# A change to a kernel

A Trainium2 kernel in raw Bass. Each change is traced through the code before it is run; then its result is given, and at the end why.

## The inputs

From the reference program:

~~~python
kernel_name = 'mk_xattn_ffn_d1_seqx_r2_4e2d91'
~~~

The reference program's inputs, by name, type and shape:

~~~text
x: float32 [8, 512, 2048]
ctx_4096: float32 [8, 512, 2048]
L0_xattn_Wt: float32 [512, 512]
L0_xattn_Wp: float32 [512, 512]
L0_xattn_Wg: float32 [512, 512]
L0_xattn_Wz: float32 [512, 64]
L0_xattn_gn_w: float32 [512]
L0_xattn_gn_b: float32 [512]
L0_ffn_up: float32 [16, 128, 512]
L0_ffn_down: float32 [16, 512, 128]
L0_ffn_perm: int32 [2048]
~~~

## The kernel

This version passes the check below. Parts that the changes do not touch are left out, as marked.

~~~python
from collections import Counter, defaultdict
from contextlib import ExitStack
import concourse.bass as bass
from concourse import mybir
F32 = mybir.dt.float32
F32R = mybir.dt.float32r
I32 = mybir.dt.int32
U32 = mybir.dt.uint32
ALU = mybir.AluOpType
ACT = mybir.ActivationFunctionType
AXIS = mybir.AxisListType
B = 8
C = 512
D = 2048
P = 128
NT = C // P
# ... lines 17 to 21 left out
NRAW = 3
NFB = 6
TURN = [(15.9, 19.0, 22.3, 25.5)] + [(13.5, 17.7, 22.8, 30.65)] + [(13.5, 17.7, 22.2, 27.8)] * 5
SBT = 5
# ... lines 26 to 31 stand in the diff
S_LOAD = (-13, -10, -7, -2.8, -1, 3.2, 4.8, 6.8)
YHEADS = {1: (8, 9), 2: (4, 5, 6, 7)}
S_FIRST = ((-5.9, -4.9, -3.9, -2.9), (-9.9, -7.9, -5.9, -3.9))
S_LATE = {4: 2.55, 5: 2.8, 6: 3.3, 7: 4.4}
def units(i):
# ... lines 37 to 40 left out
    half = [8 * (i % 2) + h for h in range(8)]
    if i == 2:
        half = half[6:] + half[:6]
    ws = [(h, [i - 2, i - 1]) for h in half]
    if i == B - 1:
        rest = [8 * ((i + 1) % 2) + h for h in range(8)]
# ... lines 47 to 53 stand in the diff
        self.at = {}
    def up(self, signal, *key, sem=None, by=1):
        sem = sem or signal
        assert (signal, *key) not in self.at, (signal, key)
        self.n[sem] += by
        self.at[(signal, *key)] = (sem, self.n[sem])
        return (sem, self.n[sem])
    def dma(self, signal, *key, sem=None, count=1):
        return self.up(signal, *key, sem=sem, by=16 * count)
def plan():
    n = Counts()
    at, order, free, slot = n.at, [], {}, {}
# ... lines 66 to 68 left out
    def put(t, stage, *a):
        tasks.append((t, len(tasks), stage, a))
    def take(*buffers):
        return [t for k in buffers for t in held.pop(k, [])]
    def give(token, *buffers):
        for k in buffers:
            held[k].append(token)
    def ring(what, size):
        k = nxt[what] % size
        nxt[what] += 1
        return k
    def banks(k):
        return ("PP", k, 0), ("PP", k, 1)
# ... lines 82 to 166 left out
        n.dma("sb", i, sem="sbt")
# ... lines 168 to 200 left out
        for ot in range(NT + 1):
            n.up("mvy", i, ot)
        order.append(("aggr_y", i))
    def load_wph(i):
        free["wphl", i] = take(("HX",))
        n.dma("wphl", i)
        order.append(("load_wph", i))
    def load_wpl(i):
        u = parts(i)[1]
        free["wpll", i] = take(("R", u, 0), ("R", u, 1))
        n.dma("wpll", i)
        order.append(("load_wpl", i))
# ... lines 213 to 223 stand in the diff
        if ot == blocks(i) - 1:
            u = parts(i)[1]
            give(t, ("HX",), ("R", 0, 0), ("R", 0, 1))
            give(t, *([("R", u, 0), ("R", u, 1)] if i else [("G", 0), ("G", 1)]))
        order.append(("v_mm", i, ot))
    def v_att(i, ot):
        if ot == 0:
            free["att", i] = take(("att",))
# ... lines 232 to 283 stand in the diff
    def g_bank(i):
        return (3, 1) if i == 0 else (1, 1)
    def g_mean_mm(i):
        free["gm", i] = take(("PP", *g_bank(i)))
        give(n.up("gmm", i, 0), ("att",), *([("half",)] if i >= LOCAL else []))
        order.append(("g_mean_mm", i))
    def g_mean(i):
# ... lines 291 to 293 left out
    def g_var_mm(i):
        n.up("gmm", i, 1)
        order.append(("g_var_mm", i))
    def g_var_a(i):
# ... lines 298 to 300 left out
    def g_root(i):
# ... lines 302 to 304 left out
    def g_var_b(i):
# ... lines 306 to 310 left out
    def mean_x1(i):
# ... lines 312 to 360 left out
    def xln2(i, ct, half=None):
# ... lines 362 to 385 left out
    def load_raw(h):
        sem = f"rh{h}" if h in YHEADS[1] + YHEADS[2] else f"rw{h % 2}"
# ... lines 388 to 487 left out
        for pr in range(2):
# ... lines 489 to 506 left out
    for pr in range(2):
        put(10.5 + 0.1 * pr, fold_hi, pr)
        put(10.7 + 0.1 * pr, fold_lo, pr)
    for k, h in enumerate((10, 11, 12, 13, 14, 15, 0, 1, 2, 3)):
        t = 17 + 1.8 * k
        put(t, load_raw, h)
# ... lines 513 to 519 stand in the diff
    kept = []
    for i in range(B):
        s0 = base[i]
        nb = blocks(i)
        local = i >= LOCAL
        y0, v0, f0 = s0 + 16, s0 + 32, s0 + 32 + nb
        first = i == 0
# ... lines 527 to 542 left out
        for q in range(NQ):
            for ct in range(NT):
                t = s0 + 6 + 2.1 * ct + 0.4 * q + (1.9 if ct == 3 else 0)
                t = 10.4 + 1.4 * ct + 0.22 * q if first else s0 + 11 + 2.1 * ct + 0.5 * q if i == 1 else t
                put(t, bn_x, i, ct, q)
        if first:
            for ct in range(NT):
                put(5.4 + 1.7 * ct, load_x, i, ct)
        put(y0 + 2.2 + late, aggr_x, i)
# ... lines 552 to 558 stand in the diff
        for q, t in enumerate((y0 - 1, y0 + 1.2, y0 + 2.6, y0 + 4.6)):
            for ct in range(NT):
                put(t + 0.25 * ct + late, row_c, i, q, ct)
                put(y0 - 1.5 + 2.4 * q + 0.5 * ct + 2 * late, add_c, i, q, ct)
        put(y0 + 5.8 + late, sum_c, i)
        put(y0 + 5.9 + late, store_sum, i)
        put(y0 + (7.1 if local else 7.6 + late), spread_sum, i)
        for c1 in range(NT):
# ... lines 567 to 588 stand in the diff
            for pr in range(2):
                t = y0 + 4 * q + 2 * pr + (3 if (i, q, pr) == (2, 3, 0) else 2)
# ... lines 591 to 593 left out
        if i:
            put(s0 + 12.5 if i > LOCAL else y0 + 1, load_wph, i)
            put(y0 + 12.1, load_wpl, i)
        for ot in range(nb):
# ... lines 598 to 618 stand in the diff
        put(e + 0.9, shift_x1, i)
        put(e + 1.8, turn_sd, i)
        put(e + 1.9, store_sd, i)
        put(f0 + 43 if last else f0 + 29.5 if i == 0 else e + 5, spread_sd, i)
        for ct in range(NT):
            for half in range(2 if last else 0):
                put(e + 1.1 + 1.5 * (4 * half + ct), xln2, i, ct, half)
# ... lines 626 to 677 left out
    for t, _, stage, a in sorted(tasks, key=lambda t: t[:2]):
# ... lines 679 to 682 left out
class Passed:
    def __init__(self, engine, sems):
        self.engine, self.sems, self.seen = engine, sems, {}
    def wait_ge(self, sem, value):
        if self.seen.get(sem, 0) < value:
            self.seen[sem] = value
            self.engine.wait_ge(self.sems[sem], value)
# ... lines 690 to 692 left out
def build_in(nc, ctx, x, cx, xT, cT, Wt, WpT, Wg, WpS, WgS, WzT, gnw, gnb, up, down, perm, outs):
    def sb(name, shape, dt=F32):
        return ctx.enter_context(nc.sbuf_tensor(name, shape, dt))
    def f32(ap):
        return ap.bitcast(F32)
    order, at, free, slot, total = plan()
    S = {name: ctx.enter_context(nc.semaphore("s_" + name)) for name in total}
    PP = [ctx.enter_context(nc.psum_tensor(f"PP{k}", [P, 2, 512], F32)) for k in range(4)]
# ... lines 701 to 703 left out
    HX = sb("HX", [P, 4, 512], F32R)
    RAW = [sb(f"RAW{k}", [P, 4, 512]) for k in range(NRAW)]
    WC = sb("WC", [P, 2, NT, C], F32R)
    WW = [sb(f"WW{k}", [P, 4, 512], F32R) for k in range(2)]
    GG = sb("GG", [P, 4, 512], F32R)
    G = [GG[:, 2 * k:2 * k + 2, :] for k in range(2)]
    FB = sb("FB", [P, NFB, 512])
    SMM = sb("SMM", [P, 4, 512])
    SM = [SMM[:, 2 * k:2 * k + 2, :].rearrange("p a n -> p (a n)").rearrange("p (r k c) -> p k r c", r=4, k=2)
# ... lines 713 to 721 stand in the diff
    half = sb("half", [P, 2, NT])
    bn1 = sb("bn1", [P, NT, NQ * 6])
# ... lines 724 to 730 left out
    rs = sb("rs", [P, 3, NT])
# ... lines 732 to 741 left out
    gm = sb("gm", [P, 2, NT])
    sm = sb("sm", [P, 6, NT])
# ... lines 744 to 750 stand in the diff
    def cols(k):
        return slice(k * W, (k + 1) * W)
    def part(k):
        return slice(k * P, (k + 1) * P)
    def raw_tile(h):
        name, k = slot["rw", h][0]
        return FB[:, k:k + 2, :] if name == "FB" else RAW[k][:, 2 * (h % 2):2 * (h % 2) + 2, :]
    def s_bank(c1):
        return PP[c1 // 2][:, c1 % 2, :]
# ... lines 760 to 764 left out
    def h_tile(f, p, lo):
        name, *k = slot["h", f, p]
        if name == "HX":
            return HX[:, 2 * lo:2 * lo + 2, :]
        return R[k[0]][:, 4 * k[1] + 2 * lo:4 * k[1] + 2 * lo + 2, :]
    def rows_of(f):
        return FB[:, slot["fb", f], :]
    def w_tile(w):
# ... lines 773 to 780 stand in the diff
        name, k = slot["tb", i, q][0]
        t = FB[:, 0:4, :] if name == "FB" else SMM[:] if name == "SM" else RAW[k][:]
# ... lines 783 to 789 left out
    def tensor(eng):
        pe = Passed(eng, S)
        for stage, *a in order:
# ... lines 793 to 833 left out
            elif stage == "v_mm":
# ... lines 835 to 837 left out
                pe.wait_ge(*(at["wphl", i] if i else at["wph",]))
                pe.wait_ge(*at["sevh", i, NT - 1])
                for j, l in enumerate((HX, wpl_unit(i))):
                    if j:
                        pe.wait_ge(*(at["wpll", i] if i else at["wpl",]))
                    for c1 in range(NT):
                        eng.matmul(s_bank(ot), l[:, c1, part(ot)], R[0][:, c1, :], start=(c1 == 0 and j == 0),
                                   stop=False)
                pe.wait_ge(*at["sevl", i, NT - 1])
                for c1 in range(NT):
                    t = eng.matmul(s_bank(ot), HX[:, c1, part(ot)], R[0][:, 4 + c1, :], start=False,
# ... lines 849 to 863 stand in the diff
                for t in free["gm", i]:
                    pe.wait_ge(*t)
                pe.wait_ge(*at["avg", 3])
                pe.wait_ge(*at["mvy", i, NT])
# ... lines 868 to 875 stand in the diff
                pe.wait_ge(*at["gst", i, "sum"])
                eng.matmul(g_bank(i)[:, 8:12], avg[:], sm[:, 2, :], start=True, stop=True).then_inc(S["gmm"], 1)
# ... lines 878 to 883 left out
                g, wt, pp = G[f % 2], w_tile(w), PP[slot["up", f, p]]
# ... lines 885 to 908 left out
    def scalar(eng):
        act = Passed(eng, S)
        for stage, *a in order:
            if stage == "fold_hi":
                pr = a[0]
# ... lines 914 to 929 stand in the diff
                eng.copy(HX[:], RAW[slot["wp"]][:]).then_inc(S["wph"], 1)
            elif stage == "s_hi":
# ... lines 932 to 936 left out
            elif stage == "y_hi":
# ... lines 938 to 941 left out
                eng.copy(R[slot["y", i, q]][:, 0:4, :], RAW[slot["c", i, q]][:]).then_inc(S["yhi"], 1)
            elif stage == "row_c":
# ... lines 944 to 950 left out
                eng.activation(FB[:, CJ, :], RAW[slot["c", i, q]][:, ct, :], ACT.Identity, scale=1.0,
                               accum_out=sxc[:, ct, q:q + 1]).then_inc(S["cs"], 1)
            elif stage == "y_ev":
# ... lines 954 to 957 left out
                eng.copy(Z[:, 2 * pr:2 * pr + 2, cols(q)], PP[2 + pr][:]).then_inc(S["yev"], 1)
            elif stage == "s_evh":
                i, c1 = a
                act.wait_ge(*at["sfix", i, c1])
                act.wait_ge(*at["rs1", i])
                if c1 == 0:
                    for t in free["sev", i]:
# ... lines 965 to 970 stand in the diff
                cs = slice(hf * 1024, (hf + 1) * 1024)
                act.wait_ge(*at["nm1", i, 1])
# ... lines 973 to 982 left out
                eng.activation(junk, Z[:, ct, cs], ACT.Square, bias=nm1[:, 1, ct:ct + 1], scale=1.0,
                               accum_out=sq[:, ct, hf:hf + 1]).then_inc(S["sq"], 1)
            elif stage == "xln2":
                i, ct, half = a
# ... lines 987 to 990 left out
                eng.activation(Z[:, ct, cs], Z[:, ct, cs], ACT.Identity, bias=nm2[:, ct:ct + 1],
                               scale=rs[:, 1, ct:ct + 1]).then_inc(S["xln2"], 1)
            elif stage == "g_hi":
# ... lines 994 to 997 left out
                eng.copy(G[f % 2][:, 0, :], rows_of(f)).then_inc(S["ghi"], 1)
# ... lines 999 to 1006 left out
    def vector(eng):
        dve = Passed(eng, S)
        for stage, *a in order:
            if stage == "constants":
                eng.memset(half[:, 0, :], -0.5).then_inc(S["half"], 1)
                eng.memset(half[:, 1, :], 0.5).then_inc(S["half"], 1)
# ... lines 1013 to 1016 left out
                eng.memset(every[:], 1.0 / 64).then_inc(S["avg"], 1)
                eng.memset(colc[:], 0.0).then_inc(S["zero"], 1)
# ... lines 1019 to 1026 stand in the diff
                eng.tensor_tensor(GG[:, 2:4, :], FB[:, 4:6, :], f32(HX[:, 2:4, :]),
                                  ALU.subtract).then_inc(S["abl"], 1)
            elif stage == "s_dot":
# ... lines 1030 to 1049 stand in the diff
                dve.wait_ge(*at["wch", pr])
                eng.tensor_tensor(WC[:, 1, 2 * pr:2 * pr + 2, :], PP[2 + pr][:],
                                  f32(WC[:, 0, 2 * pr:2 * pr + 2, :]), ALU.subtract).then_inc(S["wcl"], 1)
# ... lines 1053 to 1056 left out
            elif stage == "aggr_x":
# ... lines 1058 to 1066 left out
                eng.tensor_scalar(nmu[:], mv1[:, :, 0], -1.0, None, ALU.mult).then_inc(S["nmu"], 1)
# ... lines 1068 to 1078 left out
            elif stage == "add_c" and a[0] == 0:
# ... lines 1080 to 1082 left out
                eng.tensor_tensor(X[:, ct, cols(q)], X[:, ct, cols(q)], RAW[slot["c", i, q]][:, ct, :],
                                  ALU.add).then_inc(S["xc"], 1)
            elif stage == "sum_c":
# ... lines 1086 to 1093 left out
                eng.tensor_reduce(colc[:, 0:NT], sxc[:], AXIS.X, ALU.add).then_inc(S["sst"], 1)
# ... lines 1095 to 1098 left out
                eng.scalar_tensor_tensor(out=scol[:], in0=mv1[:, :, 0], scalar=float(D), in1=colc[:, 0:NT],
                                         op0=ALU.mult, op1=ALU.add).then_inc(S["sst"], 1)
            elif stage == "s_fix":
# ... lines 1102 to 1105 left out
                bank = s_bank(c1)
                eng.scalar_tensor_tensor(out=bank, in0=FB[:, SBT, :],
                                         scalar=nmu[:, c1:c1 + 1], in1=bank, op0=ALU.mult,
                                         op1=ALU.add).then_inc(S["sfix"], 1)
            elif stage == "s_evl":
                i, c1 = a
                dve.wait_ge(*at["sevh", i, c1])
                eng.scalar_tensor_tensor(out=R[0][:, 4 + c1, :], in0=s_bank(c1), scalar=rs[:, 0, c1:c1 + 1],
                                         in1=f32(R[0][:, c1, :]), op0=ALU.mult,
                                         op1=ALU.subtract).then_inc(S["sevl"], 1)
            elif stage == "bn_y":
                i, q, ot = a
# ... lines 1118 to 1130 left out
            elif stage == "v_att":
                i, ot = a
                dve.wait_ge(*at["vmm", i, ot])
                dve.wait_ge(*at["wg", i])
# ... lines 1135 to 1141 stand in the diff
                i = a[0]
                gst = S["gst"]
                dve.wait_ge(*at["gmm", i, 0])
# ... lines 1145 to 1152 stand in the diff
                dve.wait_ge(*at["gst", i, "square"])
                eng.tensor_tensor(sm[:, 2, :], sm[:, 1, :], mvy[:, :, 1], ALU.add).then_inc(gst, 1)
                if i >= LOCAL:
                    dve.wait_ge(*at["gst", i, "high"])
                eng.tensor_scalar(sm[:, 3, :], gm[:, 0, :], 64.0, None, ALU.mult).then_inc(gst, 1)
            elif stage == "g_var_a":
                i = a[0]
                gst = S["gst"]
                dve.wait_ge(*at["gmm", i, 1])
                dve.wait_ge(*at["gst", i, "att"])
                eng.tensor_tensor(sm[:, 4, :], g_bank(i)[:, 8:12], sm[:, 3, :], ALU.mult).then_inc(gst, 1)
                dve.wait_ge(*at["gst", i, "va"])
                eng.tensor_tensor(sm[:, 4, :], sm[:, 4, :], sm[:, 3, :], ALU.mult).then_inc(gst, 1)
            elif stage == "g_var_b":
                i = a[0]
                gst = S["gst"]
                dve.wait_ge(*at["gpw", i, 1])
                eng.tensor_tensor(sm[:, 0, :], rs[:, 2, :], sm[:, 3, :], ALU.mult).then_inc(gst, 1)
                dve.wait_ge(*at["gst", i, "r"])
# ... lines 1172 to 1174 left out
                eng.tensor_tensor(sm[:, 5, :], sm[:, 0, :], gw[:], ALU.mult).then_inc(gst, 1)
                dve.wait_ge(*at["gst", i, "A"])
                eng.tensor_tensor(sm[:, 1, :], gm[:, 1, :], sm[:, 5, :], ALU.mult).then_inc(gst, 1)
                dve.wait_ge(*at["gst", i, "mA"])
# ... lines 1179 to 1181 left out
                eng.tensor_tensor(bc[:], gb[:], sm[:, 1, :], ALU.subtract).then_inc(gst, 1)
# ... lines 1183 to 1240 left out
                eng.tensor_tensor(h_tile(f, p, 1), PP[slot["up", f, p]][:], f32(h_tile(f, p, 0)),
                                  ALU.subtract).then_inc(S["hlo"], 1)
# ... lines 1243 to 1248 left out
    def gpsimd(eng):
        pool = Passed(eng, S)
        for stage, *a in order:
# ... lines 1252 to 1279 left out
            elif stage == "root_x":
# ... lines 1281 to 1287 left out
                eng.tensor_tensor(rs[:, 0, :], ve[:, 0, :], half[:, 0, :], ALU.pow).then_inc(S["rs1"], 1)
            elif stage == "root_x1":
                i = a[0]
                pool.wait_ge(*at["vr", i])
                eng.tensor_scalar(ve[:, 1, :], vr[:], 1.0 / D, EPS, ALU.mult, ALU.add).then_inc(S["rs2"], 1)
# ... lines 1293 to 1295 left out
                eng.tensor_tensor(rs[:, 1, :], ve[:, 1, :], half[:, 0, :], ALU.pow).then_inc(S["rs2"], 1)
# ... lines 1297 to 1299 left out
                eng.tensor_tensor(sd[:, 0, :], ve[:, 1, :], half[:, 1, :], ALU.pow).then_inc(S["rs2"], 1)
            elif stage == "g_root":
                i = a[0]
                pool.wait_ge(*at["gst", i, "vaa"])
                eng.tensor_scalar(ve[:, 2, :], sm[:, 4, :], EPS, None, ALU.add).then_inc(S["gpw"], 1)
                pool.wait_ge(*at["gpw", i, 0])
                eng.tensor_tensor(rs[:, 2, :], ve[:, 2, :], half[:, 0, :], ALU.pow).then_inc(S["gpw"], 1)
# ... lines 1307 to 1315 left out
            elif stage == "add_c" and a[0]:
                i, q, ct = a
                pool.wait_ge(*at["c", i, q])
                pool.wait_ge(*at["x", i, ct])
# ... lines 1320 to 1325 stand in the diff
                pool.wait_ge(*at["glo", f])
                pool.wait_ge(*at["sdmb", b])
                rows = rows_of(f).rearrange("p (r c) -> p r c", r=4)
                eng.tensor_tensor(rows, rows, SM[b % 2][:, 0],
                                  ALU.mult).then_inc(S["rmul"], 1)
                pool.wait_ge(*at["rmul", f])
                eng.tensor_tensor(rows, rows, SM[b % 2][:, 1],
                                  ALU.add).then_inc(S["radd"], 1)
# ... lines 1334 to 1338 left out
    def sync(eng):
        sp = Passed(eng, S)
        for stage, *a in order:
            if stage == "load_setup":
                eng.dma_start(Z[:, :, 0:C], Wt.rearrange("(t p) c -> p t c", p=P)).then_inc(S["wt"], 16)
                sp.wait_ge(*at["bd0",])
# ... lines 1345 to 1350 left out
            elif stage == "load_wp":
                for t in free["wp"]:
                    sp.wait_ge(*t)
                eng.dma_start(RAW[slot["wp"]][:], WpT.rearrange("(t p) o -> p t o", p=P)).then_inc(
# ... lines 1355 to 1360 left out
            elif stage == "load_s":
                i, j = a
                k = slot["s", i, j]
                for t in free["s", i, j]:
                    sp.wait_ge(*t)
                rows = slice(256 * j, 256 * (j + 1))
                if (i, j) == (0, 0):
                    for t, sem in enumerate((S["sfirst"], S[f"raw{k}"])):
                        for e, src in enumerate((xT, cT)):
                            eng.dma_start(RAW[k][:, 2 * e + t, :],
                                          src[i, rows, :].rearrange("(p t) c -> p t c", t=2)[:, t, :]).then_inc(sem, 16)
                    continue
                eng.dma_start(RAW[k][:, 0:2, :], xT[i, rows, :].rearrange("(p t) c -> p t c", t=2)).then_inc(
                    S[f"raw{k}"], 16)
                eng.dma_start(RAW[k][:, 2:4, :], cT[i, rows, :].rearrange("(p t) c -> p t c", t=2)).then_inc(
                    S[f"raw{k}"], 16)
            elif stage == "load_x":
                i, ct = a
                for t in free["x", i, ct]:
                    sp.wait_ge(*t)
                eng.dma_start(X[:, ct, :], x[i, part(ct), :]).then_inc(S[f"xin{ct}"], 16)
            elif stage == "load_c":
                i, q = a
                k = slot["c", i, q]
                for t in free["c", i, q]:
                    sp.wait_ge(*t)
                eng.dma_start(RAW[k][:], cx[i, :, cols(q)].rearrange("(t p) d -> p t d", p=P)).then_inc(
                    S[f"raw{k}"], 16)
            elif stage == "store_x":
                i, q = a
                sp.wait_ge(*at["tr", i, q, NT - 1])
                for r in range(4):
                    eng.dma_start(xg_rows(i, q, r), tb_part(i, q, r)).then_inc(S[f"xg{q}"], 16)
            elif stage == "load_wg":
# ... lines 1395 to 1416 stand in the diff
                for t in free["m", i, g]:
                    sp.wait_ge(*t)
                for pr in range(2):
                    sp.wait_ge(*at["mst", g, pr])
                eng.dma_start(RAW[k][:], m_d[g]).then_inc(S[f"raw{k}"], 16)
            elif stage == "load_wph":
                for t in free["wphl", a[0]]:
                    sp.wait_ge(*t)
                sp.wait_ge(*at["wpk",])
                nc1 = blocks(a[0]) * P
                eng.dma_start(f32(HX[:, :, 0:nc1]), wp_d[:, 0:4, 0:nc1]).then_inc(S["wphl"], 16)
            elif stage == "load_wpl":
                for t in free["wpll", a[0]]:
                    sp.wait_ge(*t)
                sp.wait_ge(*at["wpk",])
                nc1 = blocks(a[0]) * P
                eng.dma_start(f32(wpl_unit(a[0])[:, 0:4, 0:nc1]), wp_d[:, 4:8, 0:nc1]).then_inc(S["wpll"], 16)
            elif stage == "load_w":
                w, h, j = a
                for t in free["w", w, j]:
                    sp.wait_ge(*t)
                sp.wait_ge(*at["wk", h])
                eng.dma_start(f32(w_tile(w)[:, 2 * j:2 * j + 2, :]), w_d[h, :, 2 * j:2 * j + 2, :]).then_inc(
                    S[f"w{w if w in (2, 3) else w % 2}{j}"], 16)
            elif stage == "store_sum":
                i = a[0]
                sp.wait_ge(*at["sst", i, "row"])
# ... lines 1444 to 1446 left out
            elif stage == "spread_sum":
                i = a[0]
                sp.wait_ge(*at["vs", i])
                for t in free["sb", i]:
                    sp.wait_ge(*t)
                eng.dma_start(FB[:, SBT, :], vs_d[i].partition_broadcast(P)).then_inc(S["sbt"], 16)
            elif stage == "store_sd":
                i = a[0]
                sp.wait_ge(*at["tsd", i])
# ... lines 1456 to 1458 left out
            elif stage == "spread_sd":
                i = a[0]
                sp.wait_ge(*at["vq", i])
                for t in free["sm", i]:
                    sp.wait_ge(*t)
# ... lines 1464 to 1476 left out
def kernel(x, ctx_4096, L0_xattn_Wt, L0_xattn_Wp, L0_xattn_Wg, L0_xattn_Wz, L0_xattn_gn_w, L0_xattn_gn_b,
           L0_ffn_up, L0_ffn_down, L0_ffn_perm):
    import numpy as np
# ... lines 1480 to 1486 stand in the diff
        "Wt": L0_xattn_Wt, "WpT": np.asarray(L0_xattn_Wp).T, "Wg": L0_xattn_Wg,
        "WpS": twice(L0_xattn_Wp), "WgS": twice(L0_xattn_Wg),
        "WzT": np.asarray(L0_xattn_Wz).reshape(8, 64, 64).transpose(0, 2, 1),
# ... lines 1490 to 1496 stand in the diff
        arrays["in_" + name] = a
        args.append(nc.dram_tensor("in_" + name, a.shape, mybir.dt.from_np(a.dtype), kind="ExternalInput").ap())
    args.append([nc.dram_tensor(f"out_{b}", (2048, 512), F32, kind="ExternalOutput").ap() for b in range(8)])
    build(nc, *args)
    r = run_bass_kernel_spmd(nc, [arrays], core_ids=[0])
    out = np.stack([r.results[0][f"out_{b}"] for b in range(8)])
    out = out.reshape(8, 2048, 4, 4, 32).transpose(0, 3, 2, 4, 1)
    return np.ascontiguousarray(out.reshape(8, 512, 2048))
~~~

## The check

Each version is built for the chip and then run in the instruction-level simulator with its race detector on. The run must end, and the outputs must be finite and agree with the reference within bounds. A version can fail by a data race, a semaphore race, a deadlock, NaN or inf, wrong values, a read of memory that it has not written, or a refusal by the build. The simulator fills memory that was never written with NaN and refuses most reads of bytes that still belong to an earlier tile.

## Change 1, to the kernel above

~~~diff
--- before.py
+++ after.py
@@ -26,6 +26,8 @@
 CJ = 4
 UPS = (0, 2, 3)
 LOCAL = 3
+GP = (0, 1)
+GD = (2, 3)
 STAGE = {(0, 0): (0, 1), (0, 1): (2, 3), (1, 0): (4, 5), (1, 1): (0, 1)}
 S_EARLY = ([(-1 + 0.2 * dt, 0.5 + 0.2 * dt) for dt in range(4)],
            [(2.0, 2.5), (2.25, 2.75), (3.0, 3.25), (3.5, 3.75)])
@@ -47,7 +49,7 @@
         ws = ws[:1] + [(h, [i - 1]) for h in rest] + ws[1:] + [(h, [i]) for h in range(ND)]
     return ws
 def blocks(i):
-    return NT - 1 if i >= LOCAL else NT
+    return NT - 2 if i >= LOCAL else NT
 class Counts:
     def __init__(self):
         self.n = Counter()
@@ -213,11 +215,16 @@
     def load_wg(i):
         if i == 0:
             n.dma("wg", 0, sem="wg0")
-        else:
-            k = slot["wg", i] = slot["c", i, 3] if i < 3 else ring("raw", NRAW)
+        elif i < LOCAL:
+            k = slot["wg", i] = slot["c", i, 3]
             free["wg", i] = take(("raw", k))
             n.dma("wg", i, sem=f"raw{k}")
+        else:
+            n.dma("wg", i, sem="wgl")
         order.append(("load_wg", i))
+    def keep_wg():
+        n.dma("wgk", count=2)
+        order.append(("keep_wg",))
     def v_mm(i, ot):
         free["v", i, ot] = take(("PP", ot // 2, ot % 2))
         t = n.up("vmm", i, ot)
@@ -232,52 +239,72 @@
         t = n.up("att", i, ot)
         give(t, ("PP", ot // 2, ot % 2))
         if ot == blocks(i) - 1:
-            give(t, *([("raw", slot["wg", i])] if i else [("SM", 0), ("SM", 1)]))
+            give(t, *([("HX",)] if i >= LOCAL else [("raw", slot["wg", i])] if i else [("SM", 0), ("SM", 1)]))
         order.append(("v_att", i, ot))
-    def load_ab():
-        free["ab"] = take(*[("FB", k) for k in range(2, 6)])
-        n.dma("ab", count=2)
-        order.append(("load_ab",))
-    def ab_hi():
-        free["abh"] = take(("HX",))
-        n.up("abh")
-        order.append(("ab_hi",))
-    def ab_lo():
-        free["abl"] = take(("G", 0), ("G", 1))
+    def load_ab(r):
+        free["ab", r] = take(*[("FB", k) for k in range(2, 6)])
+        n.dma("ab", r, count=2)
+        order.append(("load_ab", r))
+    def ab_hi(r):
+        free["abh", r] = take(("HX",))
+        n.up("abh", r)
+        order.append(("ab_hi", r))
+    def ab_lo(r):
+        free["abl", r] = take(("G", 0), ("G", 1))
         for k in range(2):
-            t = n.up("abl", k)
+            t = n.up("abl", r, k)
         give(t, *[("FB", k) for k in range(2, 6)])
-        order.append(("ab_lo",))
-    def m_mm(g):
-        free["mm", g] = take(*banks(2), *banks(3))
-        t = n.up("mmm", g)
-        if g:
+        order.append(("ab_lo", r))
+    def m_mm(r, e):
+        free["mm", r, e] = take(*banks(2), *banks(3))
+        t = n.up("mmm", r, e)
+        if e:
             give(t, ("HX",), ("G", 0), ("G", 1))
-        order.append(("m_mm", g))
-    def m_ev(g, pr):
-        free["mst", g, pr] = take(*[("FB", k) for k in STAGE[g, pr]])
-        give(n.up("mev", g, pr), *banks(2 + pr))
-        order.append(("m_ev", g, pr))
-    def store_m(g, pr):
-        give(n.dma("mst", g, pr, sem=f"mst{g}{pr}"), *[("FB", k) for k in STAGE[g, pr]])
-        order.append(("store_m", g, pr))
+        order.append(("m_mm", r, e))
+    def m_ev(r, e, pr):
+        free["mst", r, e, pr] = take(*[("FB", k) for k in STAGE[e, pr]])
+        give(n.up("mev", r, e, pr), *banks(2 + pr))
+        order.append(("m_ev", r, e, pr))
+    def store_m(r, e, pr):
+        give(n.dma("mst", 2 * r + e, pr, sem=f"mst{e}{pr}"), *[("FB", k) for k in STAGE[e, pr]])
+        order.append(("store_m", r, e, pr))
     def load_m(i, g):
         k = slot["m", i, g] = ring("raw", NRAW)
         free["m", i, g] = take(("raw", k))
         n.dma("m", i, g, sem=f"raw{k}")
         order.append(("load_m", i, g))
     def s_dot(i, c1, g):
-        if (c1, g) == (0, 0):
+        if (c1, g) == (0, GD[0]):
             free["dot", i] = take(("dot",))
         t = n.up("dot", i, c1, g)
-        if g:
+        if g == GD[-1]:
             give(t, ("PP", c1 // 2, c1 % 2))
         if c1 == NT - 1:
             give(t, ("raw", slot["m", i, g]))
         order.append(("s_dot", i, c1, g))
+    def sums_free(i):
+        if ("half", i) not in free:
+            free["half", i] = take(("half",))
+    def s_cp(i, c1):
+        if c1 == 0:
+            free["sf", i] = take(("SF",))
+        t = n.up("scp", i, c1)
+        give(t, ("PP", c1 // 2, c1 % 2))
+        if c1 == NT - 1:
+            give(t, ("rs1",))
+        order.append(("s_cp", i, c1))
+    def s_mul(i, g, c1):
+        t = n.up("smul", i, g, c1)
+        if (g, c1) == (GP[-1], NT - 1):
+            give(t, ("SF",))
+        order.append(("s_mul", i, g, c1))
+    def s_acc(i, g):
+        sums_free(i)
+        give(n.up("sacc", i, g), ("raw", slot["m", i, g]))
+        order.append(("s_acc", i, g))
     def dot_sum(i):
-        free["half", i] = take(("half",))
-        for g in range(2):
+        sums_free(i)
+        for g in GD:
             t = n.up("dsum", i, g)
         give(t, ("dot",), ("rs1",))
         order.append(("dot_sum", i))
@@ -513,7 +540,7 @@
         put(t + 3.3, w_hi, h)
         put(t + 3.4, w_lo, h)
         put(t + 3.5, keep_w, h)
-    base = [0, 36, 88] + [156 + 67 * k for k in range(B - 3)]
+    base = [0, 36, 88] + [156 + 66 * k for k in range(B - 3)]
     f = 0
     w = 0
     w_used = {}
@@ -552,7 +579,7 @@
         put(y0 + (2.3 + late if i else 8), root_x, i)
         for q, t in enumerate((s0 + 9, s0 + 11, s0 + 13, y0 + 1.5 + late)):
             put(t, load_c, i, q)
-        put(y0 + (12.4 if 0 < i < 3 else 4.2), load_wg, i)
+        put(s0 + 12.6 if i > LOCAL else y0 + 1.1 if local else y0 + (12.4 if i else 4.2), load_wg, i)
         for q, t in enumerate((y0 - 3, y0 + 0.4, y0 + 4.3, y0 + 8.3)):
             put(t, y_hi, i, q)
             put(t + 0.2, y_lo, i, q)
@@ -567,22 +594,33 @@
             put(y0 + 10.0 + 0.55 * c1 if local else y0 + 11.3 + (0.6 if i < 2 else 0) + 0.6 * c1, s_fix, i, c1)
             put(y0 + 10.25 + 0.55 * c1 if local else y0 + 11.5 + (0.6 if i < 2 else 0) + 0.6 * c1, s_evh, i, c1)
             put(y0 + 10.9 + 0.55 * c1 if local else y0 + 12.2 + (0.6 if i < 2 else 0) + 0.6 * c1, s_evl, i, c1)
-            for g in range(2 if local else 0):
-                put(y0 + (13.0, 14.2, 15.3, 16.6)[c1] + 0.1 * g, s_dot, i, c1, g)
+            if local:
+                put(y0 + 10.3 + 0.55 * c1, s_cp, i, c1)
+                for g in GD:
+                    put(y0 + (13.0, 14.2, 15.3, 16.6)[c1] + 0.1 * (g - GD[0]), s_dot, i, c1, g)
+                put(y0 + 11.4 + 0.55 * c1, s_mul, i, GP[0], c1)
+                put(f0 + 0.3 + 0.7 * c1, s_mul, i, GP[1], c1)
         if local:
             put(y0 + 17.2, dot_sum, i)
-            put(y0 + 6.2, load_m, i, 0)
-            put(y0 + 9.0, load_m, i, 1)
-        if i == LOCAL:
-            put(s0 + 1.2, load_ab)
-            put(s0 + 4.0, ab_hi)
-            put(s0 + 4.3, ab_lo)
-            for g in range(2):
-                put(s0 + 8.4 + 1.2 * g, m_mm, g)
+            put(y0 + 14.6, s_acc, i, GP[0])
+            put(f0 + 3.4, s_acc, i, GP[1])
+            put(y0 + 4.4, load_m, i, GD[0])
+            put(y0 + 6.2, load_m, i, GP[0])
+            put(y0 + 9.0, load_m, i, GD[1])
+            put(y0 + 16.7, load_m, i, GP[1])
+        if i == 2:
+            put(s0 + 1, keep_wg)
+        if i in (LOCAL - 1, LOCAL):
+            r = i - (LOCAL - 1)
+            put(s0 + 1.2, load_ab, r)
+            put(s0 + 4.0, ab_hi, r)
+            put(s0 + 4.3, ab_lo, r)
+            for e in range(2):
+                put(s0 + 8.4 + 1.2 * e, m_mm, r, e)
                 for pr in range(2):
-                    t = s0 + 8.8 + 1.2 * (g + pr * g) + 0.05 * pr
-                    put(t, m_ev, g, pr)
-                    put(t + 0.4, store_m, g, pr)
+                    t = s0 + 8.8 + 1.2 * (e + pr * e) + 0.05 * pr
+                    put(t, m_ev, r, e, pr)
+                    put(t + 0.4, store_m, r, e, pr)
         for q in range(NQ):
             for ot in range(NT):
                 put(y0 + 4 * q + ot, y_mm, i, q, ot)
@@ -598,21 +636,22 @@
             put(v0 + ot + (0.5 if i and ot == nb - 1 else 0), v_mm, i, ot)
             put(v0 + ot + ((1.4 if i else 0.5) if ot == nb - 1 else 0.95), v_att, i, ot)
         put(v0 + nb - 0.6, aggr_y, i)
-        put(f0 + 1.2, g_mean_mm, i)
-        put(f0 + 1.25, g_mean, i)
-        put(f0 + 2.3, g_var_mm, i)
-        put(f0 + 2.35, g_var_a, i)
-        put(f0 + 2.4, g_root, i)
-        put(f0 + (3.9 if first else 5.25), g_var_b, i)
+        gs0 = f0 + (3.9 if local else 0)
+        put(gs0 + 1.2, g_mean_mm, i)
+        put(gs0 + 1.25, g_mean, i)
+        put(gs0 + (2.5 if local else 2.3), g_var_mm, i)
+        put(gs0 + (2.55 if local else 2.35), g_var_a, i)
+        put(gs0 + (2.6 if local else 2.4), g_root, i)
+        put(gs0 + (3.4 if local else 3.9 if first else 5.25), g_var_b, i)
         last = i == B - 1
         for k in range(8):
             ct, hf = k // 2, k % 2
-            t = f0 + 5 + 0.8 * k if first else f0 + 3.25 + 2 * (k + 2) if last else base[i + 1] - 0.3 + 0.95 * k
+            t = f0 + 5 + 0.8 * k if first else f0 + 7.45 + 2 * k if last else base[i + 1] - 0.3 + 0.95 * k
             put(t, x1_piece, i, ct, hf)
             put(t + (1.2 if last else 0.9), square_x1, i, ct, hf)
             if hf and not last:
                 put(t + 0.1, load_x, i + 1, ct)
-        put(f0 + (4.1 if first else 5.26), mean_x1, i)
+        put(gs0 + (3.45 if local else 4.1 if first else 5.26), mean_x1, i)
         e = f0 + 12 if first else f0 + 22.8 if last else base[i + 1] + 8.6
         put(e, sum_sq, i)
         put(e + 0.1, root_x1, i)
@@ -713,9 +752,10 @@
           for k in range(2)]
     avg = sb("avg", [P, P])
     every = sb("every", [P, P])
-    dot = sb("dot", [P, 2, NT])
-    dotj = sb("dotj", [P, 2, NT])
-    ag = sb("ag", [P, 2])
+    SF = sb("SF", [P, NT, C])
+    dot = sb("dot", [P, len(GD), NT])
+    dotj = sb("dotj", [P, len(GD), NT])
+    ag = sb("ag", [P, 4])
     perm_sb = sb("perm_sb", [P, ND], I32)
     gw = sb("gw", [P, NT])
     gb = sb("gb", [P, NT])
@@ -744,7 +784,8 @@
     bc = sb("bc", [P, NT])
     xg_d = [nc.dram_tensor(f"xg_scratch{b}", [D, C], F32, kind="Internal") for b in range(B)]
     w_d = nc.dram_tensor("w_scratch", [ND, P, 4, 512], F32, kind="Internal")
-    m_d = nc.dram_tensor("m_scratch", [2, P, NT, C], F32, kind="Internal")
+    m_d = nc.dram_tensor("m_scratch", [4, P, NT, C], F32, kind="Internal")
+    wg_d = nc.dram_tensor("wg_scratch", [P, 4, 256], F32, kind="Internal")
     wp_d = nc.dram_tensor("wp_scratch", [P, 8, 512], F32, kind="Internal")
     vs_d = nc.dram_tensor("vs_scratch", [B, C], F32, kind="Internal")
     vq_d = nc.dram_tensor("vq_scratch", [B, 4, 2, P], F32, kind="Internal")
@@ -773,8 +814,10 @@
         return R[2][:, 4 * (w - 2):4 * (w - 2) + 4, :] if w in (2, 3) else WW[w % 2]
     def wpl_unit(i):
         return R[2 if i % 2 else 1] if i else GG
-    def wg_tile(i):
-        return RAW[slot["wg", i]] if i else SMM
+    def wg_tile(i, ot):
+        if i >= LOCAL:
+            return f32(HX[:, 2 * ot:2 * ot + 2, 256:512])
+        return (RAW[slot["wg", i]] if i else SMM)[:, ot, :].rearrange("p (s o) -> p s o", s=2)
     def g_bank(i):
         return PP[3][:, 1, :] if i == 0 else PP[1][:, 1, :]
     def tb_tile(i, q):
@@ -849,15 +892,15 @@
                                    stop=(c1 == NT - 1))
                 t.then_inc(S["vmm"], 1)
             elif stage == "m_mm":
-                g = a[0]
-                for t in free["mm", g]:
+                r, e = a
+                for t in free["mm", r, e]:
                     pe.wait_ge(*t)
-                pe.wait_ge(*at["abh",])
-                pe.wait_ge(*at["abl", 1])
+                pe.wait_ge(*at["abh", r])
+                pe.wait_ge(*at["abl", r, 1])
                 for c1 in range(NT):
                     bank = PP[2 + c1 // 2][:, c1 % 2, :]
-                    eng.matmul(bank, HX[:, g, part(c1)], HX[:, 2 + g, :], start=True, stop=False)
-                    t = eng.matmul(bank, HX[:, g, part(c1)], GG[:, 2 + g, :], start=False, stop=True)
+                    eng.matmul(bank, HX[:, e, part(c1)], HX[:, 2 + e, :], start=True, stop=False)
+                    t = eng.matmul(bank, HX[:, e, part(c1)], GG[:, 2 + e, :], start=False, stop=True)
                 t.then_inc(S["mmm"], 1)
             elif stage == "g_mean_mm":
                 i = a[0]
@@ -868,8 +911,9 @@
                 pe.wait_ge(*at["att", i, blocks(i) - 1])
                 t = eng.matmul(g_bank(i)[:, 0:8], avg[:], am[:].rearrange("p a b -> p (a b)"), start=True, stop=True)
                 if i >= LOCAL:
-                    pe.wait_ge(*at["dsum", i, 1])
-                    t = eng.matmul(g_bank(i)[:, 12:14], every[:], ag[:], start=True, stop=True)
+                    pe.wait_ge(*at["dsum", i, GD[-1]])
+                    pe.wait_ge(*at["sacc", i, GP[-1]])
+                    t = eng.matmul(g_bank(i)[:, 12:16], every[:], ag[:], start=True, stop=True)
                 t.then_inc(S["gmm"], 1)
             elif stage == "g_var_mm":
                 i = a[0]
@@ -914,16 +958,17 @@
                 act.wait_ge(*at["wc", pr])
                 eng.copy(WC[:, 0, 2 * pr:2 * pr + 2, :], PP[2 + pr][:]).then_inc(S["wch"], 1)
             elif stage == "ab_hi":
-                act.wait_ge(*at["ab",])
-                for t in free["abh"]:
+                r = a[0]
+                act.wait_ge(*at["ab", r])
+                for t in free["abh", r]:
                     act.wait_ge(*t)
                 eng.copy(HX[:], FB[:, 2:6, :]).then_inc(S["abh"], 1)
             elif stage == "m_ev":
-                g, pr = a
-                act.wait_ge(*at["mmm", g])
-                for t in free["mst", g, pr]:
+                r, e, pr = a
+                act.wait_ge(*at["mmm", r, e])
+                for t in free["mst", r, e, pr]:
                     act.wait_ge(*t)
-                k = STAGE[g, pr][0]
+                k = STAGE[e, pr][0]
                 eng.copy(FB[:, k:k + 2, :], PP[2 + pr][:]).then_inc(S["mev"], 1)
             elif stage == "wp_hi":
                 act.wait_ge(*at["wp",])
@@ -965,6 +1010,21 @@
                         act.wait_ge(*t)
                 eng.activation(R[0][:, c1, :], s_bank(c1), ACT.Identity,
                                scale=rs[:, 0, c1:c1 + 1]).then_inc(S["sevh"], 1)
+            elif stage == "s_cp":
+                i, c1 = a
+                act.wait_ge(*at["sfix", i, c1])
+                act.wait_ge(*at["rs1", i])
+                if c1 == 0:
+                    for t in free["sf", i]:
+                        act.wait_ge(*t)
+                eng.activation(SF[:, c1, :], s_bank(c1), ACT.Identity, scale=rs[:, 0, c1:c1 + 1]).then_inc(S["scp"], 1)
+            elif stage == "s_acc":
+                i, g = a
+                act.wait_ge(*at["smul", i, g, NT - 1])
+                for t in free["half", i]:
+                    act.wait_ge(*t)
+                m = RAW[slot["m", i, g]][:].rearrange("p a n -> p (a n)")
+                eng.activation(m, m, ACT.Identity, scale=1.0, accum_out=ag[:, g:g + 1]).then_inc(S["sacc"], 1)
             elif stage == "square_x1":
                 i, ct, hf = a
                 k = 2 * ct + hf
@@ -1019,8 +1079,9 @@
                 eng.memset(cold[:], 0.0).then_inc(S["zero"], 1)
                 eng.memset(Z[:, 0, 1024:1536], 0.0).then_inc(S["bd0"], 1)
             elif stage == "ab_lo":
-                dve.wait_ge(*at["abh",])
-                for t in free["abl"]:
+                r = a[0]
+                dve.wait_ge(*at["abh", r])
+                for t in free["abl", r]:
                     dve.wait_ge(*t)
                 eng.tensor_tensor(HX[64:128, 0:2, :], FB[64:128, 2:4, :], f32(HX[64:128, 0:2, :]),
                                   ALU.subtract).then_inc(S["abl"], 1)
@@ -1030,20 +1091,20 @@
                 i, c1, g = a
                 dve.wait_ge(*at["sfix", i, c1])
                 dve.wait_ge(*at["m", i, g])
-                if (c1, g) == (0, 0):
+                if (c1, g) == (0, GD[0]):
                     for t in free["dot", i]:
                         dve.wait_ge(*t)
-                m = RAW[slot["m", i, g]][:, c1, :]
+                m, k = RAW[slot["m", i, g]][:, c1, :], g - GD[0]
                 eng.tensor_tensor_reduce(out=m, in0=s_bank(c1), in1=m, scale=1.0, scalar=0.0, op0=ALU.mult,
-                                         op1=ALU.add, accum_out=dot[:, g, c1:c1 + 1]).then_inc(S["dot"], 1)
+                                         op1=ALU.add, accum_out=dot[:, k, c1:c1 + 1]).then_inc(S["dot"], 1)
             elif stage == "dot_sum":
                 i = a[0]
-                dve.wait_ge(*at["dot", i, NT - 1, 1])
+                dve.wait_ge(*at["dot", i, NT - 1, GD[-1]])
                 dve.wait_ge(*at["rs1", i])
                 for t in free["half", i]:
                     dve.wait_ge(*t)
-                for g in range(2):
-                    eng.tensor_tensor_reduce(out=dotj[:, g, :], in0=dot[:, g, :], in1=rs[:, 0, :], scale=1.0, scalar=0.0,
+                for k, g in enumerate(GD):
+                    eng.tensor_tensor_reduce(out=dotj[:, k, :], in0=dot[:, k, :], in1=rs[:, 0, :], scale=1.0, scalar=0.0,
                                              op0=ALU.mult, op1=ALU.add, accum_out=ag[:, g:g + 1]).then_inc(S["dsum"], 1)
             elif stage == "fold_lo":
                 pr = a[0]
@@ -1135,7 +1196,8 @@
                 if ot == 0:
                     for t in free["att", i]:
                         dve.wait_ge(*t)
-                eng.tensor_tensor_reduce(out=s_bank(ot), in0=s_bank(ot), in1=wg_tile(i)[:, ot, :], scale=1.0,
+                bank = s_bank(ot).rearrange("p (s o) -> p s o", s=2)
+                eng.tensor_tensor_reduce(out=bank, in0=bank, in1=wg_tile(i, ot), scale=1.0,
                                          scalar=0.0, op0=ALU.mult, op1=ALU.add,
                                          accum_out=am[:, 0, ot:ot + 1]).then_inc(S["att"], 1)
             elif stage == "g_mean":
@@ -1145,8 +1207,8 @@
                 eng.tensor_copy(gm[:].rearrange("p a b -> p (a b)"), g_bank(i)[:, 0:8]).then_inc(gst, 1)
                 dve.wait_ge(*at["gst", i, "gm"])
                 if i >= LOCAL:
-                    eng.tensor_copy(gm[0:64, 0, 3:4], g_bank(i)[0:64, 12:13]).then_inc(gst, 1)
-                    eng.tensor_copy(gm[64:128, 0, 3:4], g_bank(i)[64:128, 13:14]).then_inc(gst, 1)
+                    eng.tensor_copy(gm[0:64, 0, 2:4], g_bank(i)[0:64, 12:16:2]).then_inc(gst, 1)
+                    eng.tensor_copy(gm[64:128, 0, 2:4], g_bank(i)[64:128, 13:16:2]).then_inc(gst, 1)
                 eng.tensor_tensor(sm[:, 0, :], am[:, 1, :], gm[:, 1, :], ALU.subtract).then_inc(gst, 1)
                 dve.wait_ge(*at["gst", i, "diff"])
                 eng.tensor_tensor(sm[:, 1, :], sm[:, 0, :], sm[:, 0, :], ALU.mult).then_inc(gst, 1)
@@ -1320,6 +1382,12 @@
                 pool.wait_ge(*at["bn1", i, ct, NQ - 1])
                 eng.tensor_tensor(X[:, ct, cols(q)], X[:, ct, cols(q)], RAW[slot["c", i, q]][:, ct, :],
                                   ALU.add).then_inc(S["xc"], 1)
+            elif stage == "s_mul":
+                i, g, c1 = a
+                pool.wait_ge(*at["m", i, g])
+                pool.wait_ge(*at["scp", i, c1])
+                m = RAW[slot["m", i, g]][:, c1, :]
+                eng.tensor_tensor(m, m, SF[:, c1, :], ALU.mult).then_inc(S["smul"], 1)
             elif stage == "resid":
                 f, b = a
                 pool.wait_ge(*at["ghi", f])
@@ -1395,22 +1463,31 @@
                 if a[0] == 0:
                     eng.dma_start(SMM[:], Wg.rearrange("(t p) o -> p t o", p=P)).then_inc(S["wg0"], 16)
                     continue
+                if a[0] >= LOCAL:
+                    sp.wait_ge(*at["wgk",])
+                    for t in free["wphl", a[0]]:
+                        sp.wait_ge(*t)
+                    eng.dma_start(f32(HX[:, :, 256:512]), wg_d[:, :, :]).then_inc(S["wgl"], 16)
+                    continue
                 k = slot["wg", a[0]]
                 for t in free["wg", a[0]]:
                     sp.wait_ge(*t)
-                nb = blocks(a[0])
-                eng.dma_start(RAW[k][:, 0:nb, :], Wg[0:nb * P, :].rearrange("(t p) o -> p t o", p=P)).then_inc(
-                    S[f"raw{k}"], 16)
+                eng.dma_start(RAW[k][:], Wg.rearrange("(t p) o -> p t o", p=P)).then_inc(S[f"raw{k}"], 16)
+            elif stage == "keep_wg":
+                for t in range(2):
+                    eng.dma_start(wg_d[:, 2 * t:2 * t + 2, :],
+                                  Wg[t * P:(t + 1) * P, :].rearrange("p (s o) -> p s o", s=2)).then_inc(S["wgk"], 16)
             elif stage == "load_ab":
-                for t in free["ab"]:
+                r = a[0]
+                for t in free["ab", r]:
                     sp.wait_ge(*t)
-                eng.dma_start(FB[:, 2:4, :], WpS).then_inc(S["ab"], 16)
-                eng.dma_start(FB[:, 4:6, :], WgS).then_inc(S["ab"], 16)
+                eng.dma_start(FB[:, 2:4, :], WpS[:, 2 * r:2 * r + 2, :]).then_inc(S["ab"], 16)
+                eng.dma_start(FB[:, 4:6, :], WgS[:, 2 * r:2 * r + 2, :]).then_inc(S["ab"], 16)
             elif stage == "store_m":
-                g, pr = a
-                sp.wait_ge(*at["mev", g, pr])
-                k = STAGE[g, pr][0]
-                eng.dma_start(m_d[g, :, 2 * pr:2 * pr + 2, :], FB[:, k:k + 2, :]).then_inc(S[f"mst{g}{pr}"], 16)
+                r, e, pr = a
+                sp.wait_ge(*at["mev", r, e, pr])
+                k = STAGE[e, pr][0]
+                eng.dma_start(m_d[2 * r + e, :, 2 * pr:2 * pr + 2, :], FB[:, k:k + 2, :]).then_inc(S[f"mst{e}{pr}"], 16)
             elif stage == "load_m":
                 i, g = a
                 k = slot["m", i, g]
@@ -1480,7 +1557,7 @@
     import concourse.bacc as bacc
     from concourse.bass_utils import run_bass_kernel_spmd
     def twice(w):
-        w = np.asarray(w)[384:512].reshape(2, 64, 512)
+        w = np.asarray(w)[256:512].reshape(4, 64, 512)
         return np.concatenate([w, w], axis=1).transpose(1, 0, 2)
     ins = {
         "x": x, "cx": ctx_4096, "xT": np.asarray(x).transpose(0, 2, 1), "cT": np.asarray(ctx_4096).transpose(0, 2, 1),
@@ -1490,7 +1567,7 @@
         "gnw": np.asarray(L0_xattn_gn_w).reshape(4, 128).T, "gnb": np.asarray(L0_xattn_gn_b).reshape(4, 128).T,
         "up": L0_ffn_up, "down": L0_ffn_down, "perm": np.asarray(L0_ffn_perm).reshape(16, 128).T,
     }
-    nc = bacc.Bacc("TRN2", target_bir_lowering=False, num_devices=1)
+    nc = bacc.Bacc("TRN2", target_bir_lowering=False, num_devices=1, dynamic_dma_scratch_size=8192)
     arrays, args = {}, []
     for name, a in ins.items():
         a = np.ascontiguousarray(a)
~~~

### Trace

1. The diff, hunk by hunk.
- Constants `GP = (0, 1)`, `GD = (2, 3)`; `blocks(i)` is 2 for i >= 3.
- `load_wg` for local i uses sem `wgl` with no take; `keep_wg` uses `wgk`.
- `v_att` gives HX for local i. The ab and m stages gain round r; `mst` is keyed 2r+e on sem `mst{e}{pr}`.
- `s_dot` runs over GD. New `s_cp` (SF, banks PP0/PP1, `rs1`), `s_mul`, `s_acc`, `sums_free` (`half`).
- Times: base step 66, four `load_m` per local batch, m rounds at i = 2 and 3, g stages put from a base `gs0` that is 3.9 after f0 in local batches.
- SBUF: SF [128,4,512], `ag` [128,4]. DRAM: `m_d` with 4 groups, `wg_d`.
- `wg_tile(i, ot)` reads HX columns 256:512 for local i.
- PE: the second `g_mean_mm` matmul writes columns 12:16.
- ACT: `s_cp`, `s_acc`. DVE: `s_dot`, `dot_sum`, `v_att`, `g_mean` indices. Pool: `s_mul`. SP: the loads.
- Host: `twice` takes rows 256:512; scratch size 8192.

2. Values of m. `twice` gives [128,4,512] with group g = rows 256+64g. Round r loads groups 2r, 2r+1, and `store_m` writes `m_d[2r+e]`. `load_m` waits on `at["mst", g, pr]` for g = 0..3, which matches the key `2 * r + e`. Channel tile 2 holds groups 0 and 1, tile 3 holds groups 2 and 3. `12:16:2` copies ag sums 0 and 2 into partitions 0:64 of gm columns 2 and 3; `13:16:2` copies sums 1 and 3 into partitions 64:128. The mapping is right. GP sums m·SF, where SF is the bank scaled by rs; GD scales by rs in `dot_sum`. Both forms give the same sum. Columns 12:16 are disjoint from 0:8 and 8:12, and each matmul there is a single start-and-stop write.

3. `wg_tile` layout. `keep_wg` puts Wg row t·128+p, split in two halves of 256, at `wg_d[p, 2t+s, :]`. The load puts it at `HX[:, 2t+s, 256:512]`. `v_att` reads `HX[:, 2*ot:2*ot+2, 256:512]` for ot = 0, 1 against the bank viewed as (s=2, 256). `load_wph` fills only columns 0:nc1 = 0:256, and `v_mm` reads `part(ot)` up to column 255, so the two loads are disjoint.

4. Is the HX write ordered? `load_wg` waits on `free["wphl", i]`, taken at s0+12.5 (i > 3) or y0+1 (i = 3), before `load_wg` at s0+12.6 or y0+1.1. Those tokens include `v_att`'s give of the previous batch. `v_att` waits on `at["wg", i]`. `wgl` has one DMA in flight per batch. `sp.wait_ge(*at["wgk",])` asks for 32, the full count. Closed.

5. Shared semaphores. `ab` reaches 32 in round 0 and 64 in round 1; round 1 takes FB 2..5, whose tokens follow `ab_lo`. `mst{e}{pr}` goes 16 then 32. The second store follows `m_ev`, which takes the STAGE FB slots, whose token chain descends from the first store. `load_m` for g = 0 waits for 16 on `mst00` at batch 3, y0+6.2, while the round-1 store to 32 was issued at s0+9.2. Can the 16 be met by round-1 increments? Round 1's store is ordered behind a wait on 16, so round 0 had landed already. Closed.

6. Raw ring, NRAW = 3, local batch, times from y0. Slots must be given back before the next take in plan order. Loads: c0, c1, c2 at −7, −5, −3 take slots k, k+1, k+2; c3 at 1.5+late takes k; m2 at 4.4 takes k+1; m0 at 6.2 takes k+2; m3 at 9.0 takes k; m1 at 16.7 takes k+1.
- m2 replaces c1: `y_hi` 0.4, `row_c` up to 1.95+late, `add_c` up to 2.4+2·late.
- m0 replaces c2: `y_hi` 4.3, `add_c` up to 4.8+2·late.
- m3 replaces c3: `y_lo` 8.5, `add_c` up to 7.2+2·late.
- m1 replaces m2, given by `s_dot` c1 = 3 at 16.6, before 16.7.
The value of `late` is left out. The passing code loaded wg at 4.2, m0 at 6.2 and m1 at 9.0 into the same three ring positions, so the new times are equal or later against unchanged gives. m1 is given by `s_acc` at f0+3.4 = s0+37.4. The times of the next ring loads are left out.

7. PSUM banks. For each c1, `s_evh` (10.25) and `s_cp` (10.3) run on ACT, then `s_evl` (10.9) runs on DVE. The lines:
- `s_cp`: `act.wait_ge(*at["sfix", i, c1])`, then `eng.activation(SF[:, c1, :], s_bank(c1), ...)`.
- `s_evl`: `dve.wait_ge(*at["sevh", i, c1])` only, then `in0=s_bank(c1)`.
Does anything order `s_evl` against `s_cp`? For c1 = 0, ACT runs evh0, cp0, evh1. DVE's order is fix0 (10.0), fix1 (10.55), evl0 (10.9). evl0 is released by `sevh` of c1 = 0, the moment at which ACT begins cp0 on the same bank `PP[0][:, 0, :]`. No DVE line before `s_evl` waits on the same batch's `scp`; Pool's `s_mul` does. The `s_evl` stage is printed whole and is unchanged. The same holds for c1 = 1, 2, 3 and batches 3..7. The Trainium skill, "PSUM — Partial Sum Buffer", states that a ScalarE read and a VectorE read on one bank and quadrant at once raise a collision, with colliding readers getting wrong data. Both reads cover all 128 partitions. The pair is unordered on one bank.

8. `s_dot` also reads the banks on DVE. It follows evl3, which waited on evh3, and ACT's FIFO puts cp0..cp2 ahead of evh3. cp3 comes after evh3, so `s_dot` c1 = 3 has no printed edge to it either; it is much later in time. `v_mm` takes banks 0 and 1 with the `scp` token, so the PE write is ordered after cp.

9. SF and ag. `s_cp` c1 = 0 waits on `free["sf"]`, given by the last `s_mul`. `s_mul` waits on `m` and `scp`. `s_acc` waits on `smul` for c1 = 3, a count that covers c1 = 0..2. The `half` tokens are taken once, at y0+14.6, and shared with `dot_sum`. `g_mean_mm` at f0+5.1 waits on `sacc` for g = 1, whose count of 2 per batch covers g = 0. Pool touches SBUF only. The 2048-element in-place activation is within the free-size limit.

10. Space. SF adds 4·512·4 = 8192 bytes per partition and the scratch drops from 16 KiB to 8 KiB; `ag` adds 8 bytes. The total cannot be formed, since allocations are left out. Round 0 at i = 2 (s0+1.2 to about s0+11.7) uses HX, G, FB and PP2/PP3 through take and give; the other users in that window are left out.

11. Weighing. Values, DMA ordering and semaphore counts close. The one fault that the printed lines show is step 7: ACT's `s_cp` and DVE's `s_evl` read the same PSUM bank with no semaphore between them, both released by the same event, first at batch 3, c1 = 0. It is missing on every schedule, though both accesses are reads, so it fails only where the detector counts bank conflicts between readers. The check names bank conflicts as races. A build refusal for space or a fault in left-out ring timing is possible and less supported. The forecast is a PSUM bank conflict reported as a data race.

Verdict before the run: it fails with a data race (chance of passing: 42 in 100).

### Result

The version failed with a data race.

~~~text
PsumBankConflict: PSUM bank conflict (core 0): DVE READ(PP0) and the earlier Activation READ(PP0) both use PSUM bank 0, partitions 0-31, and nothing orders them: the earlier instruction is Activation instruction #356 and engine DVE is only synchronized with Activation instructions through #355.
Prior Instruction I-10842 : ACT Activation out=[dt.float32@SF_set:[[2048, 128], [1, 512]]] in=[dt.float32@PP0_set:[[1024, 128], [1, 512]], 0, dt.float32@rs_set:[[12, 128], [1, 1]], 0] func=ActivationFunctionType.Identity  update:S[s_scp]++1
Current Instruction I-13559 : DVE TensorScalarPtr wait:S[s_sevh]>=13 out=[dt.float32r@R0_set+2048:[[4096, 128], [1, 512]]] in=[dt.float32@PP0_set:[[1024, 128], [1, 512]], dt.float32@rs_set:[[12, 128], [1, 1]], dt.float32@R0_set:[[4096, 128], [1, 512]]] op0=AluOpType.mult reverse0=False op1=AluOpType.subtract reverse1=False apply_transpose=False is_tensor_scalar_addr=False is_scalar_tensor_tensor=True is_tensor_tensor_scan=False negate_second_output=False  update:S[s_sevl]++1
~~~

## Trying a fix

Step 7 found it: Activation #356 is `s_cp` reading `PP0` after the `s_evh` that raises `s_sevh` to 13, so DVE's `s_evl` is synchronized only through #355. One repair is to make `s_evl` wait on `scp` too, which also orders the later `s_dot` of step 8.

~~~diff
--- before.py
+++ after.py
@@ -1172,4 +1172,6 @@
                 i, c1 = a
                 dve.wait_ge(*at["sevh", i, c1])
+                if i >= LOCAL:
+                    dve.wait_ge(*at["scp", i, c1])
                 eng.scalar_tensor_tensor(out=R[0][:, 4 + c1, :], in0=s_bank(c1), scalar=rs[:, 0, c1:c1 + 1],
                                          in1=f32(R[0][:, c1, :]), op0=ALU.mult,
~~~

Each `s_evl` of a local batch now follows `s_cp` on its bank, and `s_dot` follows the last `s_evl` in DVE order. The plan puts `s_cp` 0.6 before `s_evl`, and `s_cp` needs only earlier work, so the wait should add no cycle. No count or space changes. The remaining risk is a fault hidden behind this one: the longer hold of HX until `v_att`, or left-out users of the banks and raw slots. Chance of passing: 72 in 100.

The patched version passed the check.

The run confirms that the one added wait suffices in the simulator; the patched version was not run on a chip. It cures the fault and keeps all of the change. It gives up the unsafe overlap of `s_evl` with `s_cp` on one bank. Making `s_cp` wait for `s_evl` instead would leave `s_dot` for c1 = 3 without a printed edge to `s_cp`. That `s_cp` needs only earlier work rests partly on left-out lines.

## Why change 1 failed

The rule is from the Trainium skill, "PSUM — Partial Sum Buffer": accesses by two engines to one bank and quadrant need ordering, reads against reads included. On a chip an overlap raises `PSUM_COLLISION` (status 1004) and the readers mostly get wrong data. Before the change `s_evh` was ACT's last read of the bank before `s_evl`, so the wait on `sevh` covered it. The new wait counts an increment carried by the `s_cp` activation itself.

The trace in hindsight. The forecast was right, and step 7 decided it. Three side statements of the trace are false, and none changes the verdict. Step 11 says the check names bank conflicts as races; the printed check does not mention them, and the result is what shows that the detector counts them between two reads. Step 4 says the HX tokens include the previous batch's `v_att` give; they do not: for i = 3 `v_att` of batch 2 gives its raw slot, and the printed give of HX before that take is the second `m_mm` of round 1; for i > 3 the previous batch's FFN stages, whose h tiles use HX, have taken that token before `load_wph` does. Step 5 has `load_m` for g = 0 wait for 16 on `mst00`; `Passed` drops that wait, because the load of g = 2 at y0+4.4 has already waited for 32 there. The build accepted the space left open in step 10. The patched version adds nothing but the `scp` wait, so the ring timing of step 6, which rested on the left-out `late`, raised nothing in the simulator. Step 8's gap at c1 = 3 is closed there, since DVE runs `s_evl` for c1 = 3 before `s_dot`. Step 5's chain through FB tokens rested partly on left-out lines.

To carry over. When a change adds an access to a PSUM bank, list every access to that bank and quadrant by the other engines and check that semaphore waits order each of them before or after the new instruction itself, not just its predecessor; two reads need ordering too.
